# A change to a kernel

A Trainium2 kernel in raw Bass. Each change is traced through the code before it is run; then its result is given, and at the end why.

## The inputs

From the reference program:

~~~python
kernel_name = 'mk_perceiver_d1_seqx_r4_abe5f5'
~~~

The reference program's inputs, by name, type and shape:

~~~text
x: float32 [1, 128, 256]
ctx_1024: float32 [1, 12544, 256]
L0_xattn_W_q: float32 [256, 256]
L0_xattn_b_q: float32 [256]
L0_xattn_W_k: float32 [256, 256]
L0_xattn_b_k: float32 [256]
L0_xattn_W_v: float32 [256, 256]
L0_xattn_b_v: float32 [256]
L0_xattn_W_o: float32 [256, 256]
L0_xattn_b_o: float32 [256]
L0_attn_w_q: float32 [1024, 256]
L0_attn_w_kv: float32 [128, 256]
L0_attn_w_out: float32 [256, 1024]
L0_attn_ln_g: float32 [256]
L0_attn_ln_b: float32 [256]
L0_attn_lno_g: float32 [256]
L0_attn_lno_b: float32 [256]
L0_ffn_Wqkv: float32 [6, 256, 3072]
L0_ffn_q_scale: float32 [6, 64]
L0_ffn_k_scale: float32 [6, 64]
L0_ffn_Wo: float32 [6, 1024, 256]
L0_ffn_ln_g: float32 [6, 256]
L0_ffn_ln_b: float32 [6, 256]
L0_ffn_W1: float32 [6, 256, 1364]
L0_ffn_b1: float32 [6, 1364]
L0_ffn_W2: float32 [6, 682, 256]
L0_ffn_b2: float32 [6, 256]
~~~

## The kernel

This version passes the check below. Parts that the changes do not touch are left out, as marked.

~~~python
from contextlib import ExitStack
import concourse.bass as bass
import numpy as np
from concourse import mybir
F32 = mybir.dt.float32
BF16 = mybir.dt.bfloat16
I32 = mybir.dt.int32
ALU = mybir.AluOpType
ACT = mybir.ActivationFunctionType
AX_X = mybir.AxisListType.X
P = 128
D = 256
DB = D // P
S = 12544
XH, XD = 16, 16
HT = P // XD
XS = float(XD) ** -0.5
C1 = 448
# ... lines 19 to 24 stand in the diff
HP = H // 2
FF = 682
FB = -(-FF // P)
FR = FF - (FB - 1) * P
DEPTH = 6
WINDOW = 64
MQA_SCALE = float(HD) ** -1.0
QK_SCALE = 8.0
EPS = 1e-5
# ... lines 34 to 52 stand in the diff
    half = np.arange(0, HD, 2, dtype=np.float32)
    freqs = i.astype(np.float32)[:, None] * (1.0 / 10000.0 ** (half / HD)).astype(np.float32)[None, :]
    base = (half + 0.4 * HD) / (1.4 * HD)
    power = (i - P // 2) / (WINDOW // 2)
    scale = (base[None, :].astype(np.float32) ** power[:, None].astype(np.float32)).astype(np.float32)
    cos, sin = np.cos(freqs), np.sin(freqs)
    for c0, s0, sc in ((COSQ, SINQ, scale), (COSK, SINK, 1.0 / scale)):
        t[:, c0:c0 + HD] = np.concatenate([cos * sc, cos * sc], 1)
        t[:, s0:s0 + HD] = np.concatenate([-sin * sc, sin * sc], 1)
    return t
def build(nc, x, ctxT, wqT, wkT, wvT, woT, aq, akv, ao, wqkv, wo, w1, w2, cols, rows, consts, out):
    with ExitStack() as ctx:
        def sb(name, shape, dt=F32):
            return ctx.enter_context(nc.sbuf_tensor(name, shape, dt))
        known = {}
        def sem(name):
            if name not in known:
                known[name] = ctx.enter_context(nc.semaphore(name))
            return known[name]
        ps = ctx.enter_context(nc.psum_tensor("ps", [P, 8, 512], F32))
# ... lines 73 to 75 left out
        keysT = arena[:].rearrange("p (t n) -> p t n", t=DB)
        place = [0]
        def view(n, c=None):
            v = arena[:, place[0]:place[0] + n]
            place[0] += n
            return v if c is None else v.rearrange("p (g c) -> p g c", c=c)
        wqkv_s = view(DB * 3 * INNER, 3 * INNER)
        wo_s = view(HP * D, D)
        w1_s = view(DB * 2 * FF, 2 * FF)
        w2_s = view(FB * D, D)
# ... lines 86 to 108 stand in the diff
        rowv = sb("rowv", [P, ROWS])
        con = sb("con", [P, CONSTS])
        ones = sb("ones", [P, P])
        zeros = sb("zeros", [P, P])
        xt = sb("xt", [P, D])
        zt = sb("zt", [P, D])
        xn = sb("xn", [P, D])
        xn2 = sb("xn2", [P, D])
# ... lines 117 to 125 left out
        stats = sb("stats", [P, 2, 6])
        mv = sb("mv", [P, 2])
        rstd = sb("rstd", [P, 1])
        smax = sb("smax", [P, H])
        ssum = sb("ssum", [P, H])
        sinv = sb("sinv", [P, H])
        nrm = sb("nrm", [P, 2, H])
        rnrm = sb("rnrm", [P, 2, H])
        newt = sb("newt", [P, 2, H])
        rtab = sb("rtab", [P, 4, HD])
# ... lines 136 to 144 stand in the diff
        wq_s, wk_s, wv_s, wxo_s = (wx[:, n] for n in range(4))
        ident = con[:, IDENT:IDENT + P]
        shiftm = con[:, SHIFT:SHIFT + P]
        def blocks(w):
            return w.rearrange("(b p) n -> p b n", p=P)
        ctx_v = blocks(ctxT)
        def bc(v, g, c):
# ... lines 152 to 157 stand in the diff
            def load(dst, src, name):
                sp.dma_start(dst, src).then_inc(sem(name), 16)
            load(xt[:], x, "x_in")
            load(con[:], consts, "con_in")
            load(colv[:], cols, "col_in")
            load(wq_s, blocks(wqT), "wq_in")
            load(wk_s, blocks(wkT), "wk_in")
            for c in range(2):
                load(ctx1[:, c], ctx_v[:, :, c * C1:(c + 1) * C1], f"ctx1_in{c}")
# ... lines 167 to 189 stand in the diff
            w2_loads(w2[0])
            with sp.Fori(1, DEPTH) as i:
                sp.wait_ge(sem("v_projected"), i * 2)
                load(wqkv_s, blocks(wqkv[bass.ds(i, 1)].rearrange("a c n -> (a c) n")), "wqkv_in")
                sp.wait_ge(sem("attn_projected"), i + 1)
                load(wo_s, blocks(wo[bass.ds(i, 1)].rearrange("a c n -> (a c) n")), "wo_in")
                sp.wait_ge(sem("lin_projected"), i)
                load(w1_s, blocks(w1[bass.ds(i, 1)].rearrange("a c n -> (a c) n")), "w1_in")
                sp.wait_ge(sem("ffn_projected"), i)
                w2_loads(w2[bass.ds(i, 1)].rearrange("a c n -> (a c) n"))
            sp.wait_ge(sem("result"), 1)
            load(out, xn[:], "stored")
# ... lines 202 to 207 stand in the diff
            nc.gpsimd.memset(kT2[:], 0.0).then_inc(sem("mqa_keys_zero"), 1)
            nc.gpsimd.memset(warm[:, 0:1], 0.0).then_inc(sem("gelu_warm"), 1)
            nc.gpsimd.memset(warm[:, 1:2], 0.0).then_inc(sem("exp_warm"), 1)
            pool.wait_ge(sem("con_in"), 16)
            nc.gpsimd.tensor_copy(ident16[:], ident)
            for m, c0 in enumerate((CAUSAL, BAND)):
# ... lines 214 to 229 stand in the diff
            pool.wait_ge(sem("col_in"), 16)
            def layer_vectors(i):
                G = nc.gpsimd
                G.tensor_copy(fcol[:, 0:2 * DB].rearrange("p (b g) -> p g b", g=2),
                              colv[:, FG:B1A].rearrange("p (g l b) -> p g l b", g=2, b=DB)[:, :, bass.ds(i, 1), :]
                              .rearrange("p g l b -> p g (l b)"))
                G.tensor_copy(fcol[:, 2 * DB:].rearrange("p (g f) -> p g f", g=2),
                              colv[:, B1A:COLS].rearrange("p (g l f) -> p g l f", g=2, f=FB)[:, :, bass.ds(i, 1), :]
                              .rearrange("p g l f -> p g (l f)"))
                half = HD // 2
# ... lines 240 to 251 left out
        def _(pe):
            mm = nc.tensor.matmul
            def project(dst, lhsT, rhs):
                for n, (a, b) in enumerate(zip(lhsT, rhs)):
                    last = mm(dst, a, b, start=n == 0, stop=n == len(lhsT) - 1)
                return last
# ... lines 258 to 262 left out
            pe.wait_ge(sem("xq_normed"), 1)
            transpose_blocks(banks(7, 1, P), xn).then_inc(sem("xq_turned"), 1)
            pe.wait_ge(sem("wq_in"), 16)
            pe.wait_ge(sem("xqT_ready"), 1)
            for t in range(DB):
                last = project(ps[:, 6, t * P:(t + 1) * P], [wq_s[:, b, t * P:(t + 1) * P] for b in range(DB)],
                               [xT[:, b, :] for b in range(DB)])
            last.then_inc(sem("queries_projected"), 1)
            def project_keys(c, b, arrived, free=None):
                pe.wait_ge(sem(f"ctx1_in{b}"), arrived)
                if free is not None:
                    pe.wait_ge(sem("keys_kept"), free)
                for t in range(DB):
# ... lines 276 to 296 stand in the diff
                project_keys(i * 2 + 1, 1, i * 16 + 16, i * 2 + 1)
                rough_scores(i * 2, 0)
                project_keys(i * 2 + 2, 0, i * 16 + 32, i * 2 + 2)
                rough_scores(i * 2 + 1, 1)
            project_keys(N1 - 1, 1, 8 * N1, N1 - 1)
            rough_scores(N1 - 2, 0)
            rough_scores(N1 - 1, 1)
            pe.wait_ge(sem("ones_set"), 1)
            pe.wait_ge(sem("maxima_spread"), 1)
            for n in range(4):
# ... lines 307 to 327 stand in the diff
                for t in range(DB):
                    pe.wait_ge(sem("exps_ready"), c * 2 + (t + 1))
                    for h in range(t * HT, (t + 1) * HT):
                        g, j = divmod(h, 4)
                        last = mm(ps[32 * j:32 * j + VW, 4, g * P:(g + 1) * P], vaug[:, b, h, :],
                                  expd[:, b, h * P:(h + 1) * P], start=False,
                                  stop=last_step, skip_group_check=True)
# ... lines 335 to 352 stand in the diff
            pe.wait_ge(sem("xout_normed"), 1)
            transpose_blocks(banks(1, 1, P), onat).then_inc(sem("xnat_turned"), 1)
            pe.wait_ge(sem("xnatT_ready"), 1)
            pe.wait_ge(sem("wxo_in"), 16)
            project(ps[:, 2, 0:D], [xT[:, b, :] for b in range(DB)],
# ... lines 358 to 386 left out
            pe.wait_ge(sem("xa_normed"), 1)
            transpose_blocks(banks(7, 1, P), xn2).then_inc(sem("xa_turned"), 1)
            pe.wait_ge(sem("xaT_ready"), 1)
            pe.wait_ge(sem("aq_in"), 16)
# ... lines 391 to 404 left out
            with pe.Fori(0, DEPTH) as i:
                pe.wait_ge(sem("z_ready"), i * 2 + 1)
# ... lines 407 to 416 left out
                for name, n, b0 in (("k", 1, 0), ("q", 0, 2)):
                    pe.wait_ge(sem(f"{name}_rotated"), i + 1)
                    for k in range(HP):
                        src = rot[:, n * H + 2 * k:n * H + 2 * k + 2, :].rearrange("p a b -> p (a b)")
# ... lines 421 to 429 left out
                pe.wait_ge(sem("z_ready"), i * 2 + 2)
                mm(ps[:, 7, 0:P], shiftm, zt[:, P:2 * P], start=True, stop=True).then_inc(sem("z_shifted"), 1)
                pe.wait_ge(sem("f_normed"), i + 1)
                transpose_blocks(banks(0, 1, P), xn2).then_inc(sem("f_turned"), 1)
# ... lines 434 to 443 left out
                rowsof = [P] * (FB - 1) + [FR]
                project(ps[:, 5, 0:D], [uT[0:m, f, :] for f, m in enumerate(rowsof)],
                        [w2_s[0:m, f, :] for f, m in enumerate(rowsof)]).then_inc(sem("ffn_projected"), 1)
        @block.scalar
        def _(act):
            def copy(dst, src):
# ... lines 450 to 484 stand in the diff
            copy(xT[:], banks(1, 1, P)[:, 0:DB, :]).then_inc(sem("xnatT_ready"), 1)
            def attention(n4, n):
                for h in range(H):
                    if h % 4 == 0:
                        act.wait_ge(sem("bias_ready"), n4 + (h // 4 + 1))
                    last = nc.scalar.activation(probs[:, h, :], banks(4, 4, P)[:, h, :], ACT.Exp,
                                                scale=expscale[:, h:h + 1], bias=expbias[:, h:h + 1],
# ... lines 492 to 494 left out
            def turned(n4, n):
                for b in (0, 2):
                    act.wait_ge(sem("probs_turned"), n4 + (b + 1))
                    copy(probsT[:, 4 * b:4 * b + 4, :], banks(b, 1, P)).then_inc(sem("probsT_even"), 1)
                act.wait_ge(sem("weighed"), n * 2 - 1)
                copy(outT[:, 0:4, :], banks(4, 1, P)).then_inc(sem("outT_lo"), 1)
            act.wait_ge(sem("xa_turned"), 1)
            for b in range(DB):
                last = nc.scalar.activation(xT[:, b, :], ps[:, 7, b * P:(b + 1) * P], ACT.Identity,
                                            scale=colv[:, LNG + b:LNG + b + 1], bias=colv[:, LNB + b:LNB + b + 1])
            last.then_inc(sem("xaT_ready"), 1)
            act.wait_ge(sem("mqa_q_projected"), 1)
            copy(qT_s, banks(0, 2, P)).then_inc(sem("mqa_q_ready"), 1)
            attention(0, 1)
            turned(0, 1)
            with act.Fori(0, DEPTH) as i:
                act.wait_ge(sem("z_turned"), i + 1)
                copy(xT[:], banks(0, 1, P)[:, 0:DB, :]).then_inc(sem("zT_ready"), 1)
                for name, n in (("k", 1), ("q", 0), ("v", 2)):
                    for k in range(2):
                        act.wait_ge(sem(f"{name}_projected"), i * 2 + (k + 1))
                        h0 = n * H + k * HP
                        copy(qkv_s[:, h0:h0 + HP, :], banks(2 + 2 * n + k, 1, HD)).then_inc(sem(f"{name}_half_kept"), 1)
# ... lines 518 to 523 left out
                copy(kT_s[0:HD, :, 0:P], banks(0, 2, P)[0:HD]).then_inc(sem("kT_lo"), 1)
                act.wait_ge(sem("q_turned"), i + 1)
                copy(qT_s, banks(2, 2, P)).then_inc(sem("qT_ready"), 1)
                attention(i * 4 + 4, i + 2)
                act.wait_ge(sem("gelu_warm"), i + 1)
                nc.scalar.activation(warm[:, 0:1], con[:, IDENT:IDENT + 1], ACT.Gelu).then_inc(sem("gelu_warm"), 1)
                turned(i * 4 + 4, i + 2)
                act.wait_ge(sem("f_turned"), i + 1)
                for b in range(DB):
                    last = nc.scalar.activation(xT[:, b, :], ps[:, 0, b * P:(b + 1) * P], ACT.Identity,
                                                scale=fcol[:, 2 * b:2 * b + 1], bias=fcol[:, 2 * b + 1:2 * b + 2])
                last.then_inc(sem("fT_ready"), 1)
                act.wait_ge(sem("gate_projected"), i + 1)
                for f in range(FB):
                    m = P if f < FB - 1 else FR
                    nc.scalar.activation(gel[0:m, f, :], banks(3, 2, P)[0:m, f, :], ACT.Gelu,
                                         bias=fcol[0:m, 2 * DB + FB + f:2 * DB + FB + f + 1])\
                        .then_inc(sem("gelu_ready"), 1)
                act.wait_ge(sem("exp_warm"), i + 1)
                nc.scalar.activation(warm[:, 1:2], con[:, IDENT:IDENT + 1], ACT.Exp).then_inc(sem("exp_warm"), 1)
        @block.vector
        def _(dve):
            V = nc.vector
            def link(ins, name, n=1):
# ... lines 548 to 588 stand in the diff
            dve.wait_ge(sem("vaug_set"), 1)
            dve.wait_ge(sem("shift_ready"), 1)
            def step(b, n, weighed=None):
                if weighed is not None:
                    dve.wait_ge(sem("step_weighed"), weighed)
                for t in range(DB):
                    dve.wait_ge(sem("scores_ready"), n + (t + 1))
                    cut = slice(t * HT * P, (t + 1) * HT * P)
                    V.tensor_tensor(expd[:, b, cut], ps[:, 2 * t:2 * t + 2, :].rearrange("p a b -> p (a b)"),
                                    shift[:, cut], ALU.subtract).then_inc(sem("scores_shifted"), 1)
                V.tensor_copy(vaug[:, b, :, 0:XD], ps[:, 5 + b, 0:D].rearrange("p (h d) -> p h d", d=XD))\
                    .then_inc(sem("values_kept"), 1)
            step(0, 0)
            step(1, 2)
            with dve.Fori(1, N2 // 2) as i:
                for b in range(2):
                    step(b, i * 4 + 2 * b, i * 2 + (b - 1))
            dve.wait_ge(sem("xout_turned"), 1)
# ... lines 607 to 615 stand in the diff
            def attention(n4, n, negscale):
                for b in range(4):
                    dve.wait_ge(sem("sim_ready"), n4 + (b + 1))
                    hs = slice(4 * b, 4 * b + 4)
                    link(V.reduce_max(smax[:, hs], banks(4 + b, 1, P), AX_X), "sim_max", n4 + (b + 1))
                    V.tensor_tensor(expbias[:, hs], smax[:, hs], negscale[:, hs], ALU.mult)\
                        .then_inc(sem("bias_ready"), 1)
                for b in range(4):
                    hs = slice(4 * b, 4 * b + 4)
                    dve.wait_ge(sem("sim_exp"), n4 + (b + 1))
                    link(V.reciprocal(sinv[:, hs], ssum[:, hs]), "sim_inverted", n4 + (b + 1))
                    V.tensor_tensor(probs[:, hs, :], probs[:, hs, :], bc(sinv[:, hs], 4, P), ALU.mult)\
                        .then_inc(sem("probs_ready"), 1)
                for b in (1, 3):
                    dve.wait_ge(sem("probs_turned"), n4 + (b + 1))
# ... lines 631 to 638 stand in the diff
            V.tensor_copy(kT2[HD:P, P:2 * P], ps[HD:P, 2, 0:P])
# ... lines 640 to 650 stand in the diff
                    src = qkv_s[:, n * H:(n + 1) * H, :]
                    dst = rot[:, n * H:(n + 1) * H, :]
                    half = HD // 2
                    for k in range(2):
                        dve.wait_ge(sem(f"{name}_half_kept"), i * 2 + (k + 1))
                        hs = slice(k * HP, (k + 1) * HP)
                        V.tensor_tensor(dst[:, hs, :], src[:, hs, :], bg(rtab[:, 2 * n, :], HP, HD), ALU.mult)
                    V.tensor_tensor(swapped[:, :, 0:half], src[:, :, half:HD],
# ... lines 659 to 673 stand in the diff
                link(V.tensor_scalar(negscale[:], rnrm[:, 0, :], -QK_SCALE, None, ALU.mult), "scales_ready", i + 1)
                dve.wait_ge(sem("k_turned"), i + 1)
                V.tensor_copy(kT_s[HD:P, :, P:2 * P], banks(0, 2, P)[HD:P]).then_inc(sem("kT_hi"), 1)
                attention(i * 4 + 4, i + 2, negscale)
                dve.wait_ge(sem("attn_projected"), i + 2)
                V.tensor_tensor(zt[:], zt[:], ps[:, 6, 0:D], ALU.add).then_inc(sem("z_ready"), 1)
# ... lines 680 to 690 stand in the diff
                dve.wait_ge(sem("lin_projected"), i + 1)
                for f in range(FB):
                    m = P if f < FB - 1 else FR
                    dve.wait_ge(sem("gelu_ready"), i * FB + (f + 1))
                    last = V.scalar_tensor_tensor(out=uT[0:m, f, :], in0=banks(1, 2, P)[0:m, f, :],
                                                  scalar=fcol[0:m, 2 * DB + f:2 * DB + f + 1], in1=gel[0:m, f, :],
                                                  op0=ALU.add, op1=ALU.mult)
# ... lines 698 to 700 left out
                V.tensor_tensor(zt[:], zb[:], ps[:, 5, 0:D], ALU.add).then_inc(sem("z_ready"), 1)
            dve.wait_ge(sem("z_ready"), 2 * DEPTH + 1)
            V.tensor_tensor(xn[:], xt[:], zt[:], ALU.add).then_inc(sem("result"), 1)
_OUT = (P, D)
def kernel(**inputs):
# ... lines 706 to 710 left out
    def turn(w):
        return _np.ascontiguousarray(w.T)
    def cols(v, n):
        v = v.reshape(-1, v.shape[-1])
        full = _np.zeros((v.shape[0], n * P), v.dtype)
        full[:, :v.shape[1]] = v
# ... lines 717 to 723 stand in the diff
        "L0_xattn_b_v", "L0_xattn_b_o", "L0_attn_lno_g", "L0_attn_lno_b", "L0_ffn_b2",
        "L0_ffn_q_scale", "L0_ffn_k_scale")])
# ... lines 726 to 732 stand in the diff
        "w1_dram": _np.ascontiguousarray(a["L0_ffn_W1"]), "w2_dram": _np.ascontiguousarray(a["L0_ffn_W2"]),
        "cols_dram": colv, "rows_dram": rowv, "consts_dram": constants(),
# ... lines 735 to 742 left out
~~~

## The check

Each version is built for the chip and then run in the instruction-level simulator with its race detector on. The run must end, and the outputs must be finite and agree with the reference within bounds. A version can fail by a data race, a semaphore race, a deadlock, NaN or inf, wrong values, a read of memory that it has not written, or a refusal by the build. The simulator fills memory that was never written with NaN and refuses most reads of bytes that still belong to an earlier tile.

## Change 1, to the kernel above

~~~diff
--- before.py
+++ after.py
@@ -19,6 +19,12 @@
 N1 = S // C1
 C2 = 128
 N2 = S // C2
+UNIT = 2 * C2
+NU = S // UNIT
+GR = 32
+NG = D // GR
+COPIED = (0, 2, 3, 5, 7)
+DIRECT = (1, 4, 6)
 VW = XD + 1
 H, HD = 16, 64
 INNER = H * HD
@@ -34,19 +40,23 @@
 MASKED = -1e30
 NORM_FLOOR = 1e-12
 NEWTON = 3
+ROOT_STEPS = 1 + 3 * NEWTON
 ROOT_GUESS = float(0x5F3759DF)
-IDENT, SHIFT, HEADM, CAUSAL, BAND, COSQ, SINQ, COSK, SINK, CONSTS = np.cumsum(
-    [0, P, P, HT, P, P, HD, HD, HD, HD]).tolist()
+IDENT, SHIFT, HEADM, GROUPM, CAUSAL, BAND, COSQ, SINQ, COSK, SINK, CONSTS = np.cumsum(
+    [0, P, P, HT, 2, P, P, HD, HD, HD, HD]).tolist()
 BQ, BK, LNG, LNB, FG, FBIAS, B1A, B1G, COLS = np.cumsum(
     [0, DB, DB, DB, DB, DB * DEPTH, DB * DEPTH, FB * DEPTH, FB * DEPTH]).tolist()
 BV, BO, LOG, LOB, B2, QSC, KSC, ROWS = np.cumsum(
     [0, D, D, D, D, D * DEPTH, HD * DEPTH, HD * DEPTH]).tolist()
+ROW_FEATURE = np.arange(D).reshape(DB, P // GR, GR).transpose(0, 2, 1).reshape(D)
 def constants():
     t = np.zeros((P, CONSTS), np.float32)
     i = np.arange(P)
     t[:, IDENT:IDENT + P] = np.eye(P)
     t[:, SHIFT:SHIFT + P] = np.eye(P, k=1)
-    t[:, HEADM:HEADM + HT] = i[:, None] // XD == np.arange(HT)[None, :]
+    feature = ROW_FEATURE[:P]
+    t[:, HEADM:HEADM + HT] = feature[:, None] // XD == np.arange(HT)[None, :]
+    t[:, GROUPM:GROUPM + 2] = feature[:, None] % GR // XD == np.arange(2)[None, :]
     q, k = i[:, None], i[None, :]
     t[:, CAUSAL:CAUSAL + P] = np.where(k > q, MASKED, 0.0)
     t[:, BAND:BAND + P] = np.where((k > q) | (q > k + WINDOW), MASKED, 0.0)
@@ -86,23 +96,24 @@
         qkv_s = view(3 * INNER, HD)
         rot = view(2 * INNER, HD)
         squares = view(2 * INNER, HD)
+        aq_s = squares.rearrange("p g c -> p (g c)").rearrange("p (b n) -> p b n", b=DB)
         swapped = view(INNER, HD)
         qT_s = view(HP * P, P)
         kT_s = view(HP * 2 * P, 2 * P)
         assert place[0] <= DB * S
-        qbd = sb("qbd", [P, DB, HT, P])
         qbd16 = sb("qbd16", [P, DB, HT, P], BF16)
         keys16 = sb("keys16", [P, 2, DB, C1], BF16)
         ctx1 = sb("ctx1", [P, 2, DB, C1])
-        ctx2 = sb("ctx2", [P, 2, DB, C2])
-        keyst = sb("keyst", [P, 2, DB, C2])
+        ctx2 = sb("ctx2", [P, 2, DB, UNIT])
+        qstack = sb("qstack", [P, 2, NG, 2 * P], BF16)
+        kstack = sb("kstack", [P, 2, NG, UNIT], BF16)
+        queries = sb("queries", [P, DB, P])
         shift = sb("shift", [P, XH * P])
         expd = sb("expd", [P, 2, XH * P])
         vaug = sb("vaug", [P, 2, XH, VW])
         maxpart = sb("maxpart", [P, N1, XH])
         xmax = sb("xmax", [P, XH])
         wx = sb("wx", [P, 4, DB, D])
-        aq_s = sb("aq_s", [P, DB, INNER])
         akv_s = sb("akv_s", [P, DB, 2 * HD])
         ao_s = sb("ao_s", [P, HP, D])
         colv = sb("colv", [P, COLS])
@@ -136,9 +147,19 @@
         zb = sb("zb", [P, D])
         oT_s = ctx1[:].rearrange("p a b n -> p (a b n)")[:, 0:512]
         fcol = sb("fcol", [P, 2 * DB + 2 * FB])
-        onat = sb("onat", [P, D])
+        onat = queries[:].rearrange("p b q -> p (b q)")
         probs = shift[:].rearrange("p (h q) -> p h q", q=P)
-        uT = qbd[:, 0, 0:FB, :]
+        uT = ctx1[:].rearrange("p a b n -> p (a b n)")[:, 512:512 + FB * P].rearrange("p (f q) -> p f q", q=P)
+        kparts = ctx1[:].rearrange("p a b n -> p (a b n)").bitcast(BF16)[:, 0:2 * 3 * DB * UNIT].rearrange(
+            "p (u s b n) -> p u s b n", u=2, s=3, b=DB)
+        krest = keys16[:].rearrange("p a b n -> p (a b n)").bitcast(F32)[:, 0:DB * UNIT].rearrange(
+            "p (b n) -> p b n", b=DB)
+        flatstack = kstack[:].rearrange("p u g n -> p (u g n)")
+        qparts = flatstack[:, 0:3 * DB * P].rearrange("p (s b q) -> p s b q", s=3, b=DB)
+        qdiag = flatstack[:, 3 * DB * P:3 * DB * P + 3 * DB * 2 * P].rearrange("p (s b n) -> p s b n", s=3, b=DB)
+        rough = expd[:].rearrange("p a n -> p (a n)").bitcast(BF16)
+        runmax = rough[:, 0:2 * len(COPIED) * C1].rearrange("p (a n) -> p a n", a=len(COPIED))
+        copied = rough[:, 2 * len(COPIED) * C1:(2 * len(COPIED) + 4) * C1].rearrange("p (a n) -> p a n", a=2)
         probsT = expd[:, 0, :].rearrange("p (h q) -> p h q", q=P)
         outT = expd[:, 1, 0:HP * P].rearrange("p (h q) -> p h q", q=P)
         gel = expd[:, 1, HP * P:HP * P + FB * P].rearrange("p (f q) -> p f q", q=P)
@@ -152,6 +173,12 @@
             return v.unsqueeze(2).to_broadcast([P, g, c])
         def bg(v, g, c):
             return v.unsqueeze(1).to_broadcast([P, g, c])
+        def wait(eng, name, n):
+            if not isinstance(n, int) or n > 0:
+                eng.wait_ge(sem(name), n)
+        def stacked(block, half_of, dst):
+            rows_r = dst[GR * block:GR * (block + 1)]
+            return [(rows_r[:, t * NG // DB:(t + 1) * NG // DB, :], half_of[:, t, :]) for t in range(DB)]
         block = ctx.enter_context(nc.Block())
         @block.sync
         def _(sp):
@@ -167,23 +194,42 @@
             load(wv_s, blocks(wvT), "wv_in")
             load(rowv[:], rows.partition_broadcast(P), "row_in")
             load(wxo_s, blocks(woT), "wxo_in")
-            load(aq_s[:], blocks(aq), "aq_in")
             load(akv_s[:], blocks(akv), "akv_in")
+            sp.wait_ge(sem("queries_split"), 1)
+            sp.wait_ge(sem("qstack_zero"), 1)
+            for half, parts in enumerate(((0, 0, 0, 1), (2, 1, 1))):
+                for blk, s in enumerate(parts):
+                    for dst, src in (stacked(blk, qdiag[:, s], qstack[:, half])):
+                        load(dst, src, "queries_stacked")
             load(ao_s[:], blocks(ao), "ao_in")
-            for c in range(2):
-                load(ctx2[:, c], ctx_v[:, :, c * C2:(c + 1) * C2], f"ctx2_in{c}")
+            def load_values(u, b):
+                wait(sp, "values_projected", u * 2 - 2)
+                load(ctx2[:, b], ctx_v[:, :, bass.ds(u * UNIT, UNIT)], f"ctx2_in{b}")
+            load_values(0, 0)
+            load_values(1, 1)
             with sp.Fori(1, N1 // 2) as i:
                 for b in range(2):
                     sp.wait_ge(sem("keys_projected"), i * 2 + (b - 1))
                     load(ctx1[:, b], ctx_v[:, :, bass.ds(i * (2 * C1) + b * C1, C1)], f"ctx1_in{b}")
-            with sp.Fori(1, N2 // 2) as i:
+            def stack_keys(u, b):
+                sp.wait_ge(sem("part3_ready"), u + 1)
+                wait(sp, "scores_ready", u * 4 - 4)
+                for blk, s in enumerate((0, 1, 2, 0)):
+                    for dst, src in (stacked(blk, kparts[:, b, s], kstack[:, b])):
+                        load(dst, src, f"stacked{b}")
+            stack_keys(0, 0)
+            stack_keys(1, 1)
+            with sp.Fori(1, NU // 2) as i:
                 for b in range(2):
-                    sp.wait_ge(sem("values_projected"), i * 2 + (b - 1))
-                    load(ctx2[:, b], ctx_v[:, :, bass.ds(i * (2 * C2) + b * C2, C2)], f"ctx2_in{b}")
+                    load_values(i * 2 + b, b)
+                    stack_keys(i * 2 + b, b)
+            load_values(NU - 1, 0)
+            stack_keys(NU - 1, 0)
             def w2_loads(w2_i):
                 load(w2_s[:, 0:FB - 1, :], w2_i[0:(FB - 1) * P, :].rearrange("(b p) n -> p b n", p=P), "w2_in")
                 load(w2_s[0:FR, FB - 1, :], w2_i[(FB - 1) * P:FF, :], "w2_in")
-            sp.wait_ge(sem("keys_staged"), N2)
+            sp.wait_ge(sem("rest_ready"), NU)
+            load(aq_s, blocks(aq), "aq_in")
             load(wqkv_s, blocks(wqkv[0]), "wqkv_in")
             load(wo_s, blocks(wo[0]), "wo_in")
             load(w1_s, blocks(w1[0]), "w1_in")
@@ -202,6 +248,8 @@
             sp.wait_ge(sem("stored"), 16)
         @block.gpsimd
         def _(pool):
+            nc.gpsimd.memset(runmax, -3e38).then_inc(sem("runmax_set"), 1)
+            nc.gpsimd.memset(qstack[:, 1, :, :], 0.0).then_inc(sem("qstack_zero"), 1)
             nc.gpsimd.memset(ones[:], 1.0).then_inc(sem("ones_set"), 1)
             nc.gpsimd.memset(zeros[:], 0.0).then_inc(sem("zeros_set"), 1)
             nc.gpsimd.memset(vaug[:], 1.0).then_inc(sem("vaug_set"), 1)
@@ -214,16 +262,20 @@
                 for k in range(4):
                     last = nc.gpsimd.tensor_copy(masks16[:, m, k, :], con[:, c0:c0 + P])
             last.then_inc(sem("masks_ready"), 1)
-            def stage_keys(c, b, free=None):
-                if free is not None:
-                    pool.wait_ge(sem("scores_ready"), free)
-                nc.gpsimd.tensor_copy(keyst[:, b], keysT[:, :, bass.ds(c, C2)]).then_inc(sem("keys_staged"), 1)
-            pool.wait_ge(sem("keys_kept"), N1)
-            stage_keys(0, 0)
-            stage_keys(C2, 1)
-            with pool.Fori(1, N2 // 2) as i:
+            def split_keys(u, b):
+                pool.wait_ge(sem("part1_ready"), u + 1)
+                wait(pool, "part3_ready", u)
+                nc.gpsimd.tensor_tensor(krest, keysT[:, :, bass.ds(u * UNIT, UNIT)], kparts[:, b, 0], ALU.subtract)\
+                    .then_inc(sem("rest_ready"), 1)
+                pool.wait_ge(sem("part2_ready"), u + 1)
+                nc.gpsimd.tensor_tensor(kparts[:, b, 2], krest, kparts[:, b, 1], ALU.subtract)\
+                    .then_inc(sem("part3_ready"), 1)
+            split_keys(0, 0)
+            split_keys(1, 1)
+            with pool.Fori(1, NU // 2) as i:
                 for b in range(2):
-                    stage_keys(i * (2 * C2) + b * C2, b, i * 4 + (2 * b - 2))
+                    split_keys(i * 2 + b, b)
+            split_keys(NU - 1, 0)
             pool.wait_ge(sem("scores_ready"), 2 * N2)
             nc.gpsimd.memset(kT_s[:], 0.0).then_inc(sem("keys_zero"), 1)
             pool.wait_ge(sem("row_in"), 16)
@@ -276,21 +328,27 @@
                     last = project(ps[:, t, 0:C1], [wk_s[:, k, t * P:(t + 1) * P] for k in range(DB)],
                                    [ctx1[:, b, k, :] for k in range(DB)])
                 last.then_inc(sem("keys_projected"), 1)
-            def rough_scores(c, b, first=False):
-                pe.wait_ge(sem("keys_kept"), c + 1)
+            def rough_scores(c, b):
+                pe.wait_ge(sem("keys_rounded"), c + 1)
                 for hp in range(XH // 2):
-                    if not (first and hp < 2):
-                        pe.wait_ge(sem("maxima_taken"), c * 8 + (hp - 1))
+                    if hp in COPIED:
+                        a = COPIED.index(hp)
+                        b0 = 4 + 2 * ((b * len(COPIED) + a) % 2)
+                        wait(pe, "rough_copied", c * len(COPIED) + (a - 1))
+                        done = "rough_for_copy"
+                    else:
+                        b0 = 2
+                        wait(pe, "maxima_taken", c * len(DIRECT) + DIRECT.index(hp))
+                        done = "rough_for_max"
                     for k in range(2):
                         t, j = divmod(2 * hp + k, HT)
-                        last = mm(ps[:, 2 + 2 * (hp % 2) + k, 0:C1], qbd16[:, t, j, :], keys16[:, b, t, :],
-                                  start=True, stop=True)
-                    last.then_inc(sem("rough_ready"), 1)
+                        last = mm(ps[:, b0 + k, 0:C1], qbd16[:, t, j, :], keys16[:, b, t, :], start=True, stop=True)
+                    last.then_inc(sem(done), 1)
             pe.wait_ge(sem("wk_in"), 16)
             project_keys(0, 0, 16)
-            pe.wait_ge(sem("queries_rounded"), 1)
+            pe.wait_ge(sem("queries_ready"), 1)
             project_keys(1, 1, 16, 1)
-            rough_scores(0, 0, True)
+            rough_scores(0, 0)
             project_keys(2, 0, 32, 2)
             rough_scores(1, 1)
             with pe.Fori(1, N1 // 2 - 1) as i:
@@ -307,21 +365,20 @@
                 last = mm(ps[:, n, :], ones[:], expd[:, 1, n * 512:(n + 1) * 512], start=True, stop=True)
             last.then_inc(sem("shift_summed"), 1)
             pe.wait_ge(sem("zeros_set"), 1)
-            mm(ps[:, 4, :], zeros[:], qbd[:, 0, 0:4, :].rearrange("p a b -> p (a b)"), start=True, stop=False,
-               skip_group_check=True)
-            def scores(b, arrived, staged, taken=None, moved=None):
-                pe.wait_ge(sem(f"ctx2_in{b}"), arrived)
-                if moved is not None:
-                    pe.wait_ge(sem("values_kept"), moved)
-                project(ps[:, 5 + b, 0:D], [ctx2[:, b, k, :] for k in range(DB)],
+            def scores(c, j, arrived):
+                b, ub = j % 2, j // 2
+                pe.wait_ge(sem(f"ctx2_in{ub}"), arrived * 16)
+                wait(pe, "values_kept", c - 1)
+                cs = slice(b * C2, (b + 1) * C2)
+                project(ps[:, 5 + b, 0:D], [ctx2[:, ub, k, cs] for k in range(DB)],
                         [wv_s[:, k, :] for k in range(DB)]).then_inc(sem("values_projected"), 1)
-                pe.wait_ge(sem("keys_staged"), staged)
+                pe.wait_ge(sem(f"stacked{ub}"), arrived * (16 * 4 * DB))
                 for t in range(DB):
-                    if taken is not None:
-                        pe.wait_ge(sem("scores_shifted"), taken + t)
-                    for n in range(2):
-                        last = mm(ps[:, 2 * t + n, :], keyst[:, b, t, :],
-                                  qbd[:, t, 4 * n:4 * n + 4, :].rearrange("p a b -> p (a b)"), start=True, stop=True)
+                    wait(pe, "scores_shifted", c * 2 + (t - 1))
+                    for g in range(4 * t, 4 * t + 4):
+                        for part in range(2):
+                            last = mm(ps[:, g // 2, (g % 2) * 2 * P:(g % 2 + 1) * 2 * P], kstack[:, ub, g, cs],
+                                      qstack[:, part, g, :], start=part == 0, stop=part == 1)
                     last.then_inc(sem("scores_ready"), 1)
             def weigh(c, b, last_step=False):
                 pe.wait_ge(sem("values_kept"), c + 1)
@@ -335,18 +392,20 @@
                 last.then_inc(sem("step_weighed"), 1)
             pe.wait_ge(sem("wv_in"), 16)
             pe.wait_ge(sem("shift_ready"), 1)
-            scores(0, 16, 1)
-            scores(1, 16, 2, 1)
-            weigh(0, 0)
-            scores(0, 32, 3, 3, 1)
-            weigh(1, 1)
-            with pe.Fori(1, N2 // 2 - 1) as i:
-                scores(1, i * 16 + 16, i * 2 + 2, i * 4 + 1, i * 2)
-                weigh(i * 2, 0)
-                scores(0, i * 16 + 32, i * 2 + 3, i * 4 + 3, i * 2 + 1)
-                weigh(i * 2 + 1, 1)
-            scores(1, 8 * N2, N2, 2 * N2 - 3, N2 - 2)
-            weigh(N2 - 2, 0)
+            mm(ps[:, 4, :], zeros[:], shift[:, 0:512], start=True, stop=False,
+               skip_group_check=True)
+            pe.wait_ge(sem("queries_stacked"), 16 * 7 * DB)
+            for c in range(4):
+                scores(c, c, 1)
+                if c:
+                    weigh(c - 1, (c - 1) % 2)
+            with pe.Fori(1, N2 // 4) as i:
+                for j in range(4):
+                    scores(i * 4 + j, j, i + 1)
+                    weigh(i * 4 + (j - 1), (j - 1) % 2)
+            for c in (N2 - 2, N2 - 1):
+                scores(c, c % 4, N2 // 4 + 1)
+                weigh(c - 1, (c - 1) % 2)
             weigh(N2 - 1, 1, True)
             pe.wait_ge(sem("xout_kept"), 1)
             transpose_blocks(banks(0, 1, P), oT_s, 4).then_inc(sem("xout_turned"), 1)
@@ -450,35 +509,61 @@
                 return nc.scalar.activation(dst, src, ACT.Copy)
             act.wait_ge(sem("xq_turned"), 1)
             copy(xT[:], banks(7, 1, P)[:, 0:DB, :]).then_inc(sem("xqT_ready"), 1)
-            act.wait_ge(sem("queries_ready"), 1)
-            copy(qbd16[:], qbd[:]).then_inc(sem("queries_rounded"), 1)
-            def keep_keys(c, b, free=None):
+            def keep_keys(c):
                 act.wait_ge(sem("keys_projected"), c + 1)
                 for t in range(DB):
-                    nc.scalar.activation(keysT[:, t, bass.ds(c * C1, C1)], ps[:, t, 0:C1], ACT.Identity,
-                                         bias=colv[:, BK + t:BK + t + 1])
-                if free is not None:
-                    act.wait_ge(sem("rough_ready"), free)
-                for t in range(DB):
-                    last = nc.scalar.activation(keys16[:, b, t, :], ps[:, t, 0:C1], ACT.Identity,
+                    last = nc.scalar.activation(keysT[:, t, bass.ds(c * C1, C1)], ps[:, t, 0:C1], ACT.Identity,
                                                 bias=colv[:, BK + t:BK + t + 1])
                 last.then_inc(sem("keys_kept"), 1)
+            def copy_rough(c, b):
+                for a in range(len(COPIED)):
+                    n = c * len(COPIED) + a
+                    buf = (b * len(COPIED) + a) % 2
+                    act.wait_ge(sem("rough_for_copy"), n + 1)
+                    wait(act, "maxima_merged", n - 1)
+                    copy(copied[:, buf].rearrange("p (k n) -> p k n", k=2), ps[:, 4 + 2 * buf:6 + 2 * buf, 0:C1])\
+                        .then_inc(sem("rough_copied"), 1)
             act.wait_ge(sem("col_in"), 16)
-            keep_keys(0, 0)
-            keep_keys(1, 1)
-            with act.Fori(1, N1 // 2) as i:
+            keep_keys(0)
+            for c in range(2):
+                keep_keys(c + 1)
+                copy_rough(c, c)
+            with act.Fori(1, N1 // 2 - 1) as i:
                 for b in range(2):
-                    keep_keys(i * 2 + b, b, i * 16 + 8 * (b - 1))
+                    keep_keys(i * 2 + (b + 1))
+                    copy_rough(i * 2 + b, b)
+            keep_keys(N1 - 1)
+            copy_rough(N1 - 2, 0)
+            copy_rough(N1 - 1, 1)
+            def first_part(u, b):
+                wait(act, f"stacked{b}", (u - b) * (8 * 4 * DB))
+                copy(kparts[:, b, 0], keysT[:, :, bass.ds(u * UNIT, UNIT)]).then_inc(sem("part1_ready"), 1)
+            def second_part(u, b):
+                act.wait_ge(sem("rest_ready"), u + 1)
+                copy(kparts[:, b, 1], krest).then_inc(sem("part2_ready"), 1)
+            for u in range(2):
+                first_part(u, u)
+                second_part(u, u)
             act.wait_ge(sem("shift_summed"), 1)
             copy(shift[:], ps[:, 0:4, :].rearrange("p a b -> p (a b)")).then_inc(sem("shift_ready"), 1)
-            def exps(b, t, n):
-                act.wait_ge(sem("scores_shifted"), n)
-                half = expd[:, b, t * HT * P:(t + 1) * HT * P]
-                nc.scalar.activation(half, half, ACT.Exp, scale=XS).then_inc(sem("exps_ready"), 1)
-            with act.Fori(0, N2 // 2) as i:
+            def exps(c, b):
+                for t in range(DB):
+                    act.wait_ge(sem("scores_shifted"), c * 2 + (t + 1))
+                    half = expd[:, b, t * HT * P:(t + 1) * HT * P]
+                    nc.scalar.activation(half, half, ACT.Exp, scale=XS).then_inc(sem("exps_ready"), 1)
+            def unit(u, b, ahead=True):
+                exps(u * 2, 0)
+                if ahead:
+                    first_part(u + 2, b)
+                exps(u * 2 + 1, 1)
+                if ahead:
+                    second_part(u + 2, b)
+            with act.Fori(0, NU // 2 - 1) as i:
                 for b in range(2):
-                    for t in range(DB):
-                        exps(b, t, i * 4 + (2 * b + t + 1))
+                    unit(i * 2 + b, b)
+            unit(NU - 3, 0)
+            unit(NU - 2, 1, False)
+            unit(NU - 1, 0, False)
             act.wait_ge(sem("step_weighed"), N2)
             copy(oT_s, ps[:, 4, :]).then_inc(sem("xout_kept"), 1)
             act.wait_ge(sem("xnat_turned"), 1)
@@ -548,41 +633,82 @@
                 ins.then_inc(sem(name), 1)
                 dve.wait_ge(sem(name), n)
             def inverse_root(y, v, a, name, n):
-                steps = 1 + 3 * NEWTON
                 link(V.tensor_scalar(y.bitcast(I32), v.bitcast(I32), -0.5, ROOT_GUESS, ALU.mult, ALU.add),
-                     name + "_newton", n * steps + 1)
+                     name, n + 1)
                 for k in range(NEWTON):
-                    link(V.tensor_tensor(a, y, y, ALU.mult), name + "_newton", n * steps + (3 * k + 2))
+                    link(V.tensor_tensor(a, y, y, ALU.mult), name, n + (3 * k + 2))
                     link(V.scalar_tensor_tensor(out=a, in0=a, scalar=-0.5, in1=v, op0=ALU.mult, op1=ALU.mult),
-                         name + "_newton", n * steps + (3 * k + 3))
+                         name, n + (3 * k + 3))
                     link(V.scalar_tensor_tensor(out=y, in0=a, scalar=1.5, in1=y, op0=ALU.add, op1=ALU.mult),
-                         name + "_newton", n * steps + (3 * k + 4))
-            def normalize(dst, src, name, n=0):
-                link(V.bn_stats(stats[:, 0, :], src), name + "_stats", n + 1)
-                link(V.bn_aggr(mv[:], stats[:, 0, :]), name + "_moments", n + 1)
-                link(V.tensor_scalar(mv[:, 1:2], mv[:, 1:2], EPS, None, ALU.add), name + "_eps", n + 1)
-                inverse_root(rstd[:], mv[:, 1:2], newt[:, 0, 0:1], name, n)
+                         name, n + (3 * k + 4))
+            def normalize(dst, src, run):
+                n = run * (3 + ROOT_STEPS)
+                link(V.bn_stats(stats[:, 0, :], src), "norm_steps", n + 1)
+                link(V.bn_aggr(mv[:], stats[:, 0, :]), "norm_steps", n + 2)
+                link(V.tensor_scalar(mv[:, 1:2], mv[:, 1:2], EPS, None, ALU.add), "norm_steps", n + 3)
+                inverse_root(rstd[:], mv[:, 1:2], newt[:, 0, 0:1], "norm_steps", n + 3)
                 return V.tensor_scalar(dst, src, mv[:, 0:1], rstd[:, 0:1], ALU.subtract, ALU.mult)
             V.memset(expscale[:], MQA_SCALE)
             V.memset(negscale[:], -MQA_SCALE)
             dve.wait_ge(sem("x_in"), 16)
-            normalize(xn[:], xt[:], "xq").then_inc(sem("xq_normed"), 1)
+            normalize(xn[:], xt[:], 0).then_inc(sem("xq_normed"), 1)
             dve.wait_ge(sem("col_in"), 16)
             dve.wait_ge(sem("con_in"), 16)
             dve.wait_ge(sem("queries_projected"), 1)
             for t in range(DB):
                 for j in range(HT):
-                    last = V.tensor_scalar(qbd[:, t, j, :], ps[:, 6, t * P:(t + 1) * P], colv[:, BQ + t:BQ + t + 1],
-                                           con[:, HEADM + j:HEADM + j + 1], ALU.add, ALU.mult)
+                    V.tensor_scalar(qbd16[:, t, j, :], ps[:, 6, t * P:(t + 1) * P], colv[:, BQ + t:BQ + t + 1],
+                                    con[:, HEADM + j:HEADM + j + 1], ALU.add, ALU.mult)
+                last = V.tensor_scalar(queries[:, t, :], ps[:, 6, t * P:(t + 1) * P], colv[:, BQ + t:BQ + t + 1],
+                                       None, ALU.add)
             last.then_inc(sem("queries_ready"), 1)
-            with dve.Fori(0, N1) as c:
+            def round_keys(c, b):
+                dve.wait_ge(sem("keys_kept"), c + 1)
+                wait(dve, "rough_for_copy", (c - 1) * len(COPIED))
+                wait(dve, "rough_for_max", (c - 1) * len(DIRECT))
+                V.tensor_copy(keys16[:, b], keysT[:, :, bass.ds(c * C1, C1)]).then_inc(sem("keys_rounded"), 1)
+            def take_maxima(c, b, more=True):
                 for hp in range(XH // 2):
-                    dve.wait_ge(sem("rough_ready"), c * 8 + (hp + 1))
-                    b0 = 2 + 2 * (hp % 2)
-                    V.reduce_max(maxpart[:, bass.ds(c, 1), 2 * hp:2 * hp + 2].rearrange("p c h -> p (c h)"),
-                                 ps[:, b0:b0 + 2, 0:C1], AX_X).then_inc(sem("maxima_taken"), 1)
-            dve.wait_ge(sem("maxima_taken"), N1 * 8)
-            link(V.reduce_max(xmax[:], maxpart[:].rearrange("p c h -> p h c"), AX_X), "xmax_ready")
+                    if hp in COPIED:
+                        a = COPIED.index(hp)
+                        n = c * len(COPIED) + a
+                        dve.wait_ge(sem("rough_copied"), n + 1)
+                        V.tensor_tensor(runmax[:, a], runmax[:, a], copied[:, (b * len(COPIED) + a) % 2], ALU.max)\
+                            .then_inc(sem("maxima_merged"), 1)
+                    else:
+                        dve.wait_ge(sem("rough_for_max"), c * len(DIRECT) + (DIRECT.index(hp) + 1))
+                        V.reduce_max(maxpart[:, bass.ds(c, 1), 2 * hp:2 * hp + 2].rearrange("p c h -> p (c h)"),
+                                     ps[:, 2:4, 0:C1], AX_X).then_inc(sem("maxima_taken"), 1)
+                    if hp == 1 and more:
+                        round_keys(c + 1, 1 - b)
+            round_keys(0, 0)
+            dve.wait_ge(sem("queries_ready"), 1)
+            left = queries
+            for part in range(3):
+                link(V.tensor_copy(qparts[:, part], left[:]), "query_part", 2 * part + 1)
+                for k in range(2):
+                    last = V.tensor_scalar(qdiag[:, part, :, k * P:(k + 1) * P], qparts[:, part],
+                                           con[:, GROUPM + k:GROUPM + k + 1], None, ALU.mult)
+                if part < 2:
+                    link(V.tensor_tensor(queries[:], queries[:], qparts[:, part], ALU.subtract),
+                         "query_part", 2 * part + 2)
+            last.then_inc(sem("queries_split"), 1)
+            dve.wait_ge(sem("runmax_set"), 1)
+            take_maxima(0, 0)
+            take_maxima(1, 1)
+            with dve.Fori(1, N1 // 2 - 1) as i:
+                for b in range(2):
+                    take_maxima(i * 2 + b, b)
+            take_maxima(N1 - 2, 0)
+            take_maxima(N1 - 1, 1, False)
+            dve.wait_ge(sem("maxima_merged"), N1 * len(COPIED))
+            for a, hp in enumerate(COPIED):
+                V.reduce_max(xmax[:, 2 * hp:2 * hp + 2], runmax[:, a].rearrange("p (k n) -> p k n", k=2), AX_X)
+            dve.wait_ge(sem("maxima_taken"), N1 * len(DIRECT))
+            for hp in DIRECT:
+                last = V.reduce_max(xmax[:, 2 * hp:2 * hp + 2],
+                                    maxpart[:, :, 2 * hp:2 * hp + 2].rearrange("p c h -> p h c"), AX_X)
+            link(last, "xmax_ready")
             for h in range(XH):
                 last = V.tensor_scalar(expd[:, 1, h * P:(h + 1) * P], ident, xmax[:, h:h + 1], None, ALU.mult)
             last.then_inc(sem("maxima_spread"), 1)
@@ -607,9 +733,9 @@
             dve.wait_ge(sem("row_in"), 16)
             oview = ps[:, 0, :].rearrange("p (h c) -> p h c", c=32)
             link(V.reciprocal(sinv[:].unsqueeze(2), oview[:, :, XD:XD + 1]), "xsum_inverted")
-            o3 = onat[:].rearrange("p (h d) -> p h d", d=XD)
+            o3 = onat.rearrange("p (h d) -> p h d", d=XD)
             link(V.tensor_tensor(o3, oview[:, :, 0:XD], bc(sinv[:], XH, XD), ALU.mult), "xout_divided")
-            V.tensor_tensor(onat[:], onat[:], rowv[:, BV:BV + D], ALU.add).then_inc(sem("xout_normed"), 1)
+            V.tensor_tensor(onat, onat, rowv[:, BV:BV + D], ALU.add).then_inc(sem("xout_normed"), 1)
             link(V.tensor_tensor(zb[:], xt[:], rowv[:, BO:BO + D], ALU.add), "xb_ready")
             dve.wait_ge(sem("xattn_projected"), 1)
             link(V.tensor_tensor(xt[:], zb[:], ps[:, 2, 0:D], ALU.add), "x1_ready")
@@ -631,8 +757,8 @@
                     V.tensor_copy(probsT[:, 4 * b:4 * b + 4, :], banks(b, 1, P)).then_inc(sem("probsT_odd"), 1)
                 dve.wait_ge(sem("weighed"), n * 2)
                 V.tensor_copy(outT[:, 4:HP, :], banks(5, 1, P)).then_inc(sem("outT_hi"), 1)
-            link(normalize(xn[:], xt[:], "x1"), "x1_normed")
-            normalize(xn2[:], xn[:], "xa").then_inc(sem("xa_normed"), 1)
+            link(normalize(xn[:], xt[:], 1), "x1_normed")
+            normalize(xn2[:], xn[:], 2).then_inc(sem("xa_normed"), 1)
             dve.wait_ge(sem("mqa_keys_zero"), 1)
             dve.wait_ge(sem("mqa_kv_projected"), 1)
             V.tensor_copy(kT2[0:HD, 0:P], ps[0:HD, 2, 0:P])
@@ -640,11 +766,11 @@
             V.tensor_copy(vmq[:], ps[:, 3, 0:HD]).then_inc(sem("mqa_kv_ready"), 1)
             attention(0, 1, negscale)
             dve.wait_ge(sem("attn_projected"), 1)
-            link(normalize(onat[:], ps[:, 6, 0:D], "ao"), "ao_normed")
-            link(V.tensor_tensor(onat[:], onat[:], rowv[:, LOG:LOG + D], ALU.mult), "ao_scaled")
+            link(normalize(onat, ps[:, 6, 0:D], 3), "ao_normed")
+            link(V.tensor_tensor(onat, onat, rowv[:, LOG:LOG + D], ALU.mult), "ao_scaled")
             link(V.tensor_tensor(zb[:], xt[:], rowv[:, LOB:LOB + D], ALU.add), "xlb_ready")
-            link(V.tensor_tensor(xt[:], zb[:], onat[:], ALU.add), "x2_ready")
-            normalize(zt[:], xt[:], "x2").then_inc(sem("z_ready"), 1)
+            link(V.tensor_tensor(xt[:], zb[:], onat, ALU.add), "x2_ready")
+            normalize(zt[:], xt[:], 4).then_inc(sem("z_ready"), 1)
             with dve.Fori(0, DEPTH) as i:
                 dve.wait_ge(sem("layer_vectors_ready"), i + 1)
                 for name, n in (("k", 1), ("q", 0)):
@@ -659,15 +785,17 @@
                                     bg(rtab[:, 2 * n + 1, 0:half], H, half), ALU.mult)
                     link(V.tensor_tensor(swapped[:, :, half:HD], src[:, :, 0:half],
                                          bg(rtab[:, 2 * n + 1, half:HD], H, half), ALU.mult),
-                         f"{name}_swapped", i + 1)
+                         f"{name}_steps", i * (3 + ROOT_STEPS) + 1)
                     added = V.tensor_tensor(dst, dst, swapped, ALU.add)
                     if name == "q":
                         added.then_inc(sem("q_rotated"), 1)
                     dve.wait_ge(sem(f"{name}_squared"), i + 1)
-                    link(V.reduce_sum(nrm[:, n, :], squares[:, n * H:(n + 1) * H, :], AX_X), f"{name}_summed", i + 1)
+                    link(V.reduce_sum(nrm[:, n, :], squares[:, n * H:(n + 1) * H, :], AX_X), f"{name}_steps",
+                         i * (3 + ROOT_STEPS) + 2)
                     link(V.tensor_scalar(nrm[:, n, :], nrm[:, n, :], NORM_FLOOR ** 2, None, ALU.max),
-                         f"{name}_floored", i + 1)
-                    inverse_root(rnrm[:, n, :], nrm[:, n, :], newt[:, n, :], name, i)
+                         f"{name}_steps", i * (3 + ROOT_STEPS) + 3)
+                    inverse_root(rnrm[:, n, :], nrm[:, n, :], newt[:, n, :], f"{name}_steps",
+                                 i * (3 + ROOT_STEPS) + 3)
                     if name == "k":
                         V.tensor_tensor(dst, dst, bc(rnrm[:, n, :], H, HD), ALU.mult).then_inc(sem("k_rotated"), 1)
                 V.tensor_scalar(expscale[:], rnrm[:, 0, :], QK_SCALE, None, ALU.mult)
@@ -680,11 +808,13 @@
                 dve.wait_ge(sem("z_ready"), i * 2 + 2)
                 V.bn_stats(stats[:, 0, :], zt[:, 0:P])
                 dve.wait_ge(sem("z_shifted"), i + 1)
-                link(V.bn_stats(stats[:, 1, :], ps[:, 7, 0:P]), "f_stats", i + 1)
+                link(V.bn_stats(stats[:, 1, :], ps[:, 7, 0:P]), "f_steps", i * (3 + ROOT_STEPS) + 1)
                 V.tensor_tensor(zb[:], zt[:], rowv[:, bass.ds(i * D + B2, D)], ALU.add).then_inc(sem("zb_ready"), 1)
-                link(V.bn_aggr(mv[:], stats[:].rearrange("p a b -> p (a b)")), "f_moments", i + 1)
-                link(V.tensor_scalar(mv[:, 1:2], mv[:, 1:2], EPS, None, ALU.add), "f_eps", i + 1)
-                inverse_root(rstd[:], mv[:, 1:2], newt[:, 0, 0:1], "f", i)
+                link(V.bn_aggr(mv[:], stats[:].rearrange("p a b -> p (a b)")), "f_steps",
+                     i * (3 + ROOT_STEPS) + 2)
+                link(V.tensor_scalar(mv[:, 1:2], mv[:, 1:2], EPS, None, ALU.add), "f_steps",
+                     i * (3 + ROOT_STEPS) + 3)
+                inverse_root(rstd[:], mv[:, 1:2], newt[:, 0, 0:1], "f_steps", i * (3 + ROOT_STEPS) + 3)
                 V.tensor_scalar(xn2[:, 0:P], zt[:, 0:P], mv[:, 0:1], rstd[:, 0:1], ALU.subtract, ALU.mult)
                 V.tensor_scalar(xn2[:, P:D], ps[:, 7, 0:P], mv[:, 0:1], rstd[:, 0:1], ALU.subtract, ALU.mult)\
                     .then_inc(sem("f_normed"), 1)
@@ -717,7 +847,7 @@
         return full.reshape(v.shape[0] * n, P).T
     b1 = a["L0_ffn_b1"]
     colv = _np.ascontiguousarray(_np.concatenate([
-        cols(a["L0_xattn_b_q"], DB), cols(a["L0_xattn_b_k"], DB), cols(a["L0_attn_ln_g"], DB),
+        cols(a["L0_xattn_b_q"][ROW_FEATURE], DB), cols(a["L0_xattn_b_k"][ROW_FEATURE], DB), cols(a["L0_attn_ln_g"], DB),
         cols(a["L0_attn_ln_b"], DB), cols(a["L0_ffn_ln_g"], DB), cols(a["L0_ffn_ln_b"], DB),
         cols(b1[:, :FF], FB), cols(b1[:, FF:], FB)], axis=1))
     rowv = _np.concatenate([a[k].reshape(-1) for k in (
@@ -726,7 +856,7 @@
     arrays = {
         "x_in_dram": _np.ascontiguousarray(a["x"][0]),
         "ctxT_dram": turn(a["ctx_1024"][0]),
-        "wqT_dram": turn(a["L0_xattn_W_q"]), "wkT_dram": turn(a["L0_xattn_W_k"]),
+        "wqT_dram": turn(a["L0_xattn_W_q"][ROW_FEATURE]), "wkT_dram": turn(a["L0_xattn_W_k"][ROW_FEATURE]),
         "wvT_dram": turn(a["L0_xattn_W_v"]), "woT_dram": turn(a["L0_xattn_W_o"]),
         "aq_dram": turn(a["L0_attn_w_q"]), "akv_dram": turn(a["L0_attn_w_kv"]), "ao_dram": turn(a["L0_attn_w_out"]),
         "wqkv_dram": _np.ascontiguousarray(a["L0_ffn_Wqkv"]), "wo_dram": _np.ascontiguousarray(a["L0_ffn_Wo"]),
~~~

### Trace

1. Hunks in order.
 - Constants: UNIT=256, NU=49, NG=8, COPIED and DIRECT head pairs, GROUPM, ROW_FEATURE.
 - SBUF: `qbd`, `keyst`, and the separate `aq_s` and `onat` go. `qstack`, `kstack`, `queries` and a doubled `ctx2` arrive. Overlays: `aq_s` on `squares`, `kparts`/`uT` on `ctx1`, `krest` on `keys16`, `qparts`/`qdiag` on `kstack`, `runmax`/`copied` on `expd`.
 - SP: `queries_stacked`, `load_values`, `stack_keys`, later `aq_s`.
 - Pool: two memsets, `split_keys`.
 - PE: rough scores in banks 2-7, scores from stacks in banks 0-3, zeroing of bank 4 through `shift`.
 - ACT: `copy_rough`, `first_part`, `second_part`, `unit`.
 - DVE: merged step semaphores, query split, `round_keys`, `take_maxima`.
 - Host: permuted W_q, W_k and biases.

2. Space. Removed: 8192+2048+8192+1024 = 19456 B. Added: qstack 8192, kstack 8192, queries 1024, ctx2 +2048 = 19456 B. Net is zero plus 8 B of `con`. Overlays: kparts 3072 bf16 = 1536 words of 1792; krest 512 of 896; qparts+qdiag 768+1536 = 2304 of 4096; runmax+copied 6272 of 8192; uT ends at 1280 of 1792. All fit.

3. Does the algebra hold? Row 4r+g of a half holds feature 32g+r. A stack DMA sends [128,256] to [32,4,256], so destination row r, group g takes source row 4r+g. Both sides have 32768 elements. Key blocks are (0,1,2,0). Query half 0 is (0,0,0,1), giving k0q0+k1q0+k2q0+k0q1. Half 1 is (2,1,1,zero), giving k0q2+k1q1+k2q1. Column (2g+k)*128 matches head 2g+k. The zero block comes from `memset(qstack[:, 1, :, :], 0.0)`, and SP waits `qstack_zero`. Values are sound. The operands have differing shapes; the builder's acceptance is not printed.

4. Rough loop. Copy n=c*5+a uses buffer n%2. PE waits `rough_copied` n-1, so copy n-2 has left banks 4+2*buf. ACT waits `maxima_merged` n-1, so merge n-2 is done. For c=0, a=2, n=2, both waits are 1. Direct pairs use banks 2-3 after `maxima_taken` c*3+index. For the last chunk c=27, hp=7 gives n=139, count 140 = N1*5. The earlier query read of bank 6 closes on PE's `queries_ready` wait.

5. keys16 reuse. `round_keys(c)` waits `(c-1)*5` and `(c-1)*3`: chunks 0..c-2 are consumed. Read-after-write on `runmax` is carried by merged → ACT copy → `rough_copied`. The final reductions wait 140 and 84, and only written `maxpart` columns are read. Writing `expd[:, 1]` over runmax follows `link(last, "xmax_ready")`, behind the DVE reductions.

6. Could the start deadlock? SP waits `queries_split` before reloading ctx1. DVE needs `keys_kept` 1 and `queries_ready`, both from already loaded chunks. PE's project 2 needs `keys_kept` 2, available before `copy_rough(0)`. Projection 3 needs `keys_kept` 3, after copy_rough(0), which depends on rough scores 0 and on the DVE merges of chunk 0. No cycle appears. Last PE trip i=12 handles projections 25, 26 and rough 24, 25; the tail does 27, 26, 27.

7. Key splitting. `first_part(2,0)` waits 2*64=128, one unit's eight DMAs. `first_part(48,0)` waits 3072 = 24*128. krest is reused after `part3_ready` u, which follows part2. krest over keys16: ACT finished copy 139, whose pair is the last rough matmul. kparts over ctx1: ACT had waited `keys_projected` 28. Both ordered.

8. Main loop. `scores` waits `scores_shifted` c*2+(t-1), exactly chunk c-1's half t; `values_kept` c-1 frees bank 5+b. PE Fori ends at chunk 95; 96 and 97 use ub=0 with arrival 25, matching even units 0..48. SP unit u waits `values_projected` 2u-2 and `scores_ready` 4u-4, both unit u-2. `load_values(3)` needs scores(3), whose stacks are already issued. ACT unit(0) waits `rest_ready` 3 after part 1 of unit 2, and Pool proceeds. No cycle.

9. `aq_s` and weights over keysT follow `rest_ready` 49, after ACT's last part-1 read. `norm_steps` uses 13 per run: 3+10, and inverse_root starts at n+3. The loop variants use the same stride. `onat` over `queries` is long after the split.

10. `kstack` is first scratch: `qdiag` occupies flat elements 768..2303. SP issues `load(dst, src, "queries_stacked")` fourteen times, reading those bytes. Then `stack_keys(0, 0)` writes `kstack[:, 0]`, elements 0..2047, and `stack_keys(1, 1)` writes 2048 onward, covering 2048..2303. What makes the reads finish first? stack_keys(0) waits `part3_ready` 1, and `wait(sp, "scores_ready", -4)` emits nothing.

11. Trace of part3_ready: Pool waits part1/part2 from ACT, which trails rough copies, which trail PE and DVE. None of these waits on `queries_stacked`. Its only printed wait is `pe.wait_ge(sem("queries_stacked"), 16 * 7 * DB)`, just before `scores`, downstream of or beside the stacking. The intervening SP waits are `keys_projected`. DVE's writes of qdiag are ordered through `queries_split`, but no wait on `queries_stacked` orders the DMA reads.

12. Does the SP queue close it? The Trainium skill's DMA page says a later descriptor's completion implies that earlier ones finished reading only within one queue of one SDMA engine, and that nothing orders DMAs across the 16 engines. The read of a source partition and the later write of it need not share an engine: the source is spread over 128 partitions, the write covers 32. So the issuing queue alone does not settle the write-after-read on SBUF. In time the gap is the whole rough pass, so values would likely be right; only the detector would object, unless it takes one issuing queue as ordered.

13. Ranking: values, counts, banks and progress check out. The only opening is the `kstack` reuse without a wait on `queries_stacked`, at `stack_keys(0, 0)`. The forecast is a data race, with real doubt about how the detector treats DMAs of one queue.

Verdict before the run: it fails with a data race (chance of passing: 46 in 100).

### Result

The version passed the check.

## Why change 1 passed

A near version read memory that it had not written, or went out of bounds:

~~~text
RuntimeError: Attempt to read data for sbuf tensor shift (id: 14) accessed memory that's uninitialized
~~~

From that version to this one:

~~~diff
--- before.py
+++ after.py
@@ -366,6 +366,4 @@
             last.then_inc(sem("shift_summed"), 1)
             pe.wait_ge(sem("zeros_set"), 1)
-            mm(ps[:, 4, :], zeros[:], shift[:, 0:512], start=True, stop=False,
-               skip_group_check=True)
             def scores(c, j, arrived):
                 b, ub = j % 2, j // 2
@@ -395,4 +393,6 @@
             pe.wait_ge(sem("wv_in"), 16)
             pe.wait_ge(sem("shift_ready"), 1)
+            mm(ps[:, 4, :], zeros[:], shift[:, 0:512], start=True, stop=False,
+               skip_group_check=True)
             pe.wait_ge(sem("queries_stacked"), 16 * 7 * DB)
             for c in range(4):
~~~

The easiest place to break is the new source of the matmul that opens bank 4. It used to read `qbd`; now it is `mm(ps[:, 4, :], zeros[:], shift[:, 0:512], start=True, stop=False,`. On this path `shift` is first written by ACT in `copy(shift[:], ps[:, 0:4, :].rearrange("p a b -> p (a b)")).then_inc(sem("shift_ready"), 1)`, which runs after `shift_summed`. The PE line `pe.wait_ge(sem("shift_ready"), 1)` stands before the matmul, so all 512 columns are written. The zero weights would not excuse an early read.

In the near version the matmul stood after the `zeros_set` wait. PE had only incremented `shift_summed`; nothing made it wait for the ACT copy. The message names `shift` and uninitialized memory, which fits that one moved matmul call. The rule is the check's: no read of unwritten memory.

The `kstack` reuse also passed. No wait on `queries_stacked` orders its reads of `qdiag` before the `stack_keys` writes, but PE waits for the full `ctx1_in` counts of 128-partition loads that SP issues behind them, and SP waits `keys_projected` before `stack_keys`. All are issued on SP, and the detector likely takes these later writes as ordered after the earlier reads (no run isolates it). The Trainium skill's DMA page says nothing orders DMAs across the 16 engines; within one ring a later write does come after an earlier read.

The trace in hindsight. Steps 10 to 13 decided the forecast. Two facts stand: `pe.wait_ge(sem("queries_stacked"), 16 * 7 * DB)` is the only wait on `queries_stacked`, and `stack_keys(0, 0)` does not depend on it. What was missed is that PE's `ctx1_in` waits, on loads that SP issues behind the `queries_stacked` loads, reach SP through `keys_projected` before `stack_keys`. Step 12 raised a doubt about the detector, and step 13 still ranked the race first. No printed line states the detector's rule, so the code alone does not support a certain refusal.

The place no step visited is the new read of `shift`. Step 1 lists "zeroing of bank 4 through `shift`", and no later step asks who writes it. The printed code answers: the ACT copy increments `shift_ready`, and PE waits for it just above the matmul. That wait also puts the bank 4 write after ACT's last `copy_rough` read of that bank.

To carry over. When a dummy or zeroing matmul gets a new source tensor, find that tensor's first writer and the wait between them, even if its values are multiplied by zero. When scratch is reused by DMAs of one issuing queue, judge the chip hazard from the DMA page separately from what the detector reports.
